# A change to a kernel

A Trainium2 kernel in raw Bass. Each change is traced through the code before it is run; then its result is given, and at the end why.

## The inputs

From the reference program:

~~~python
kernel_name = 'mk_prb_d1_jaxref_r8_8f213f'
~~~

The reference program's inputs, by name, type and shape:

~~~text
L0_attn_x: float32 [4, 1024, 128]
L0_attn_W_attn: float32 [384, 128]
L0_attn_W_proj: float32 [128, 128]
L0_attn_lora_attn_A: float32 [128, 64]
L0_attn_lora_attn_B: float32 [64, 384]
L0_attn_lora_proj_A: float32 [128, 64]
L0_attn_lora_proj_B: float32 [64, 128]
L0_attn_bn_gamma: float32 [384]
L0_attn_bn_beta: float32 [384]
L0_ffn_W_fc: float32 [512, 128]
L0_ffn_ln_w: float32 [512]
L0_ffn_ln_b: float32 [512]
L0_ffn_W_proj: float32 [128, 512]
~~~

## The kernel

This version passes the check below. Parts that the changes do not touch are left out, as marked.

~~~python
from contextlib import ExitStack
import concourse.bass as bass
from concourse import mybir
F32, F16, BF16 = mybir.dt.float32, mybir.dt.float16, mybir.dt.bfloat16
ALU = mybir.AluOpType
ACT = mybir.ActivationFunctionType
AXX = mybir.AxisListType.X
REDUCE_ABSMAX = bass.bass_isa.ReduceOp.absmax
P = 128
BATCH, T, C, R, H = 4, 1024, 128, 64, 512
TOKENS = BATCH * T
NT = TOKENS // P
GT = 4
NG = NT // GT
QT = T // P
HC = H // P
LN_EPS, BN_EPS, Q_EPS = 1e-5, 1e-5, 1e-6
XS = 16.0
MS = 16.0
ZS = 64.0
ES = 4096.0
SLOTS = 2
MASKED = -float(2 ** 36)
ORDER = [0, 2, 4, 6, 7, 5, 3, 1]
CHUNKS = [1 if i < GT else 2 for i in ORDER]
CHUNK0 = [sum(CHUNKS[:k]) for k in range(QT)]
BATCH_CHUNKS = sum(CHUNKS)
LN_BLOCKS = [(0, 4), (4, 8), (8, 16), (16, 24), (24, 32)]
LN_BLOCK_OF = [next(i for i, (a, b) in enumerate(LN_BLOCKS) if a <= GT * g < b) for g in range(NG)]
XN_SLOTS = 4
XT_BANKS = [5, 6]
ZT_BANKS = [2, 3, 5, 6]
W_FC, W_PF, W_QKV, W_QKVT, W_O, W_OT, W_COLS = 0, 512, 1024, 1408, 1792, 1920, 2048
N_COLS = 2 * HC + 6
L_AT, L_B, L_PAT, L_PB, L_END = 0, 128, 512, 640, 768
def block_kernel(nc, x_d, w_d, lora_d, out_d):
    x_v = x_d.rearrange("b (n p) c -> p (b n) c", p=P)
    out_v = out_d.rearrange("b (n p) c -> p (b n) c", p=P)
    with ExitStack() as ctx:
        def sb(name, shape, dt=F32):
            return ctx.enter_context(nc.sbuf_tensor(name, shape, dt))
        def sem(name):
            return ctx.enter_context(nc.semaphore(name))
        x_sb = sb("x_sb", [P, NT, C])
        w_sb = sb("w_sb", [P, W_COLS + N_COLS])
        lora_sb = sb("lora_sb", [R, L_END])
        ident = sb("ident", [P, P])
# ... lines 48 to 50 left out
        az = sb("az", [R, 3, 3 * C])
        neg_half = sb("neg_half", [P, 2 * GT])
# ... lines 53 to 61 left out
        table_in = sb("table_in", [P, 1])
        table_out = sb("table_out", [P, 2])
# ... lines 64 to 73 left out
        ffn_scale = sb("ffn_scale", [P, 2])
        wm = sb("wm", [P, 3, C])
        wmT = sb("wmT", [P, 3 * C])
        woT = sb("woT", [P, C])
        two_proj = sb("two_proj", [P, C])
        gram = sb("gram", [P, C + 1])
        bn_prod = sb("bn_prod", [P, C])
        bn = sb("bn", [P, 14, 3])
        wq_scaled = sb("wq_scaled", [P, C])
        wv_scaled = sb("wv_scaled", [P, C])
        bv_bc = sb("bv_bc", [P, P])
        amax = sb("amax", [P, 10])
        m_f = sb("m_f", [P, C + 1])
# ... lines 87 to 100 left out
        qT_hi = sb("qT_hi", [P, TOKENS], F16)
        qT_lo = sb("qT_lo", [P, TOKENS], F16)
        u_hi = sb("u_hi", [P, NT, C], F16)
# ... lines 104 to 112 left out
        banks = ctx.enter_context(nc.psum_tensor("banks", [P, 8, 512], F32))
# ... lines 114 to 117 left out
        wfc_in, w_in, lora_in = sem("wfc_in"), sem("w_in"), sem("lora_in")
        consts = sem("consts")
        dve_seq = sem("dve_seq")
        pool_seq = sem("pool_seq")
        wabs_done, thr_sum, table_ready = sem("wabs_done"), sem("thr_sum"), sem("table_ready")
        wq_fc_done, wq_pf_done = sem("wq_fc_done"), sem("wq_pf_done")
# ... lines 124 to 127 left out
        prep_mm, prep_wm, woT_done, two_mm, two_done = (
            sem("prep_mm"), sem("prep_wm"), sem("woT_done"), sem("two_mm"), sem("two_done"))
# ... lines 130 to 133 left out
        zT_done, zhi_done, zlo_done, f_done, fout_done, fadd_done = (
            sem("zT_done"), sem("zhi_done"), sem("zlo_done"), sem("f_done"), sem("fout_done"), sem("fadd_done"))
        gram_cp, bn_z, bn_arg, bn_pow, bn_w, m_mm = (
            sem("gram_cp"), sem("bn_z"), sem("bn_arg"), sem("bn_pow"), sem("bn_w"), sem("m_mm"))
        m_abs, m_all, m_split, bias_done = sem("m_abs"), sem("m_all"), sem("m_split"), sem("bias_done")
        q_mm, qhi_done, qlo_done = sem("q_mm"), sem("qhi_done"), sem("qlo_done")
        u_mm, uhi_done, ulo_done, badd_done = sem("u_mm"), sem("uhi_done"), sem("ulo_done"), sem("badd_done")
# ... lines 141 to 146 left out
        def wait(eng, semaphore, value):
            if not isinstance(value, int) or value > 0:
                eng.wait_ge(semaphore, value)
        class Sequence:
            def __init__(self, eng, semaphore):
                self.eng, self.semaphore, self.count = eng, semaphore, 0
            def mark(self, instruction):
                instruction.then_inc(self.semaphore, 1)
                self.count = self.count + 1
            def settle(self, running=0):
                self.eng.wait_ge(self.semaphore, self.count - running)
            def link(self, instruction):
                self.mark(instruction)
                self.settle()
        def tokens(n, k=1):
            return bass.ds(n * P, k * P)
        @block.sync
        def _(sp):
            for k, (first, end) in enumerate(LN_BLOCKS):
                if k == 3:
                    sp.dma_start(w_sb[:, W_FC:W_PF], w_d[:, W_FC:W_PF]).then_inc(wfc_in, 16)
                sp.dma_start(x_sb[:, first:end, :], x_v[:, first:end, :]).then_inc(x_in[k], 16)
            sp.dma_start(w_sb[:, W_PF:], w_d[:, W_PF:]).then_inc(w_in, 16)
            with sp.Fori(0, BATCH) as b:
                for k in range(QT):
                    row = bass.ds(QT * b + ORDER[k], 1)
                    sp.wait_ge(fin_done, QT * b + k + 1 + SLOTS)
                    sp.dma_start(out_v[:, row, :], x_sb[:, row, :]).then_inc(out_done, 16)
            sp.wait_ge(out_done, 16 * NT)
        @block.gpsimd
        def _(pool):
            seq = Sequence(pool, pool_seq)
            pool.sem_inc(fadd_done, SLOTS)
            nc.gpsimd.memset(table_in[:], 0.0).then_inc(table_ready, 1)
            seq.mark(nc.gpsimd.memset(neg_half[:], -0.5))
            seq.mark(nc.gpsimd.memset(ident[:], 0.0))
            seq.settle()
            nc.gpsimd.affine_select(out=ident[:], in_=ident[:], compare_op=ALU.not_equal, fill=1.0,
                                    base=0, pattern=[[-1, P]], channel_multiplier=1).then_inc(consts, 1)
            nc.gpsimd.memset(xn_ring[:, :, :, C:C + 1], 1.0).then_inc(consts, 1)
            nc.gpsimd.memset(ones[:], 1.0).then_inc(consts, 1)
            seq.mark(nc.gpsimd.memset(ident_bf[:], 0.0))
            seq.mark(nc.gpsimd.memset(mask_bf[:], 0.0))
            def ln_norm(k):
                first, end = LN_BLOCKS[k]
                block_tiles = slice(first, end)
                pool.wait_ge(ln_arg_done, k + 1)
                seq.link(nc.gpsimd.tensor_tensor(ln_r[:, block_tiles], ln_arg[:, block_tiles], neg_half[:, 0:end - first], ALU.pow))
                nc.gpsimd.tensor_tensor(ln_nb[:, block_tiles], ln_nmean[:, block_tiles], ln_r[:, block_tiles],
                                        ALU.mult).then_inc(ln_nb_done, 1)
                pool.wait_ge(ln_nb_done, k + 1)
                for g in range(first // GT, end // GT):
                    wait(pool, gram_done, g + 1 - XN_SLOTS)
                    n = GT * g + GT - 1
                    nc.gpsimd.tensor_scalar(xn_ring[:, g % XN_SLOTS, GT - 1, 0:C], x_sb[:, n, :], ln_r[:, n:n + 1],
                                            ln_nb[:, n:n + 1], ALU.mult, ALU.add).then_inc(xn_pool, 1)
            ln_norm(0)
            ln_norm(1)
            seq.mark(nc.gpsimd.memset(az[:], 0.0))
            ln_norm(2)
            ln_norm(3)
            ln_norm(4)
            def normalise(g, u):
                pool.wait_ge(farg_done, g + 1)
                seq.link(nc.gpsimd.tensor_tensor(f_r[:, u, 0, :], f_arg[:, u, 0, :], neg_half[:, 0:GT], ALU.pow))
                pool.wait_ge(fneg_done, 2 * (g + 1))
                nc.gpsimd.tensor_tensor(f_r[:, u, 1, :], f_r[:, u, 0, :], f_arg[:, u, 1, :], ALU.mult).then_inc(fr_done, 1)
                pool.wait_ge(fr_done, g + 1)
                for t in range(GT - 1):
                    nc.gpsimd.tensor_scalar(g_ring[:, u, t, :], g_ring[:, u, t, :], f_r[:, u, 0, t:t + 1],
                                            f_r[:, u, 1, t:t + 1], ALU.mult, ALU.add).then_inc(z_pool, 1)
            def f_add(g):
                pool.wait_ge(fout_done, g + 1)
                rows = x_sb[:, GT * g:GT * (g + 1), :].rearrange("p t c -> p (t c)")
                nc.gpsimd.tensor_tensor(rows, rows, f_out[:, g % 2, :], ALU.add).then_inc(fadd_done, 1)
            for g in range(NG):
                if g == 2:
                    pool.wait_ge(bn_arg, 1)
                    nc.gpsimd.tensor_tensor(bn[:, 5, :], bn[:, 4, :], neg_half[:, 0:3], ALU.pow).then_inc(bn_pow, 1)
                normalise(g, g % 2)
                if g == 0:
                    seq.settle()
                    pool.wait_ge(lora_in, 16)
                    for m in range(3):
                        spread = az[:, m, :].rearrange("r (i three) -> r i three", three=3)[:, :, m]
                        nc.gpsimd.tensor_copy(spread, lora_sb[:, L_AT:L_AT + C]).then_inc(consts, 1)
                    pool.wait_ge(lnw_red, 1)
                    nc.gpsimd.partition_all_reduce(lnw_abs[:, 1:2], lnw_abs[:, 0:1], P, REDUCE_ABSMAX).then_inc(lnw_all, 1)
                if g == 1:
                    pool.wait_ge(wq_pf_done, 1)
                    nc.gpsimd.tensor_copy(wq_pf32[:], wq_pf[:]).then_inc(pf32_done, 1)
                if g == 2:
                    nc.gpsimd.tensor_copy(lnb_bc[:], lnb_c.unsqueeze(2).broadcast_to([P, HC, P])).then_inc(lnb_done, 1)
                if g >= 3:
                    f_add(g - 3)
            f_add(NG - 3)
            pool.wait_ge(m_abs, 2)
            nc.gpsimd.partition_all_reduce(amax[:, 2:4], amax[:, 0:2], P, REDUCE_ABSMAX).then_inc(m_all, 1)
            nc.gpsimd.affine_select(out=ident_bf[:], in_=ident_bf[:], compare_op=ALU.not_equal, fill=1.0,
                                    base=0, pattern=[[-1, P]], channel_multiplier=1).then_inc(consts, 1)
            nc.gpsimd.affine_select(out=mask_bf[:], in_=mask_bf[:], compare_op=ALU.is_ge, fill=MASKED,
                                    base=0, pattern=[[-1, P]], channel_multiplier=1).then_inc(consts, 1)
            f_add(NG - 2)
            f_add(NG - 1)
            with pool.Fori(0, NG) as g:
                pool.wait_ge(fadd_done, g + 1 + SLOTS)
                pool.wait_ge(bias_done, GT)
                nc.gpsimd.tensor_tensor(x_sb[:, bass.ds(GT * g, GT), :], x_sb[:, bass.ds(GT * g, GT), :], bias4[:],
                                        ALU.add).then_inc(badd_done, 1)
            def exp_bias(b, k):
                n, par = QT * b + k, k % 2
                pool.wait_ge(max_done, n + 1)
                nc.gpsimd.tensor_tensor(nbias[:, par:par + 1], nmax[:, par:par + 1], amax[:, 8:9],
                                        ALU.mult).then_inc(nb_done, 1)
            def scale_sum(b, k):
                n, slot = QT * b + k, k % 4
                pool.wait_ge(exp_done, n + 1 + SLOTS)
                nc.gpsimd.tensor_tensor(rowsum_s[:, slot:slot + 1], rowsum[:, slot:slot + 1], amax[:, 7:8],
                                        ALU.mult).then_inc(sum_done, 1)
            exp_bias(0, 0)
            exp_bias(0, 1)
            def attend(b, last):
                for k in range(QT):
                    scale_sum(b, k)
                    if k + 2 < QT:
                        exp_bias(b, k + 2)
                    elif not last:
                        exp_bias(b + 1, k + 2 - QT)
# ... lines 275 to 278 left out
        def _(act):
            act.dma_start(lora_sb[:], lora_d[:, :]).then_inc(lora_in, 16)
            act.sem_inc(exp_done, SLOTS)
            act.wait_ge(table_ready, 1)
            nc.scalar.activation(table_out[:, 0:1], table_in[:], ACT.Gelu).then_inc(table_ready, 1)
            def weight_sum(k, col, arrived):
                act.wait_ge(arrived, 16)
                wait(act, wabs_done, k)
                nc.scalar.activation(abs_junk[:], w_sb[:, col:col + H], ACT.Abs, accum_out=wabs[:, k:k + 1]).then_inc(wabs_done, 1)
            def ln_norm(g):
                act.wait_ge(ln_nb_done, LN_BLOCK_OF[g] + 1)
                wait(act, gram_done, g + 1 - XN_SLOTS)
                for t in range(GT - 1):
                    n = GT * g + t
                    nc.scalar.activation(xn_ring[:, g % XN_SLOTS, t, 0:C], x_sb[:, n, :], ACT.Identity,
                                         bias=ln_nb[:, n:n + 1], scale=ln_r[:, n:n + 1]).then_inc(xn_act, 1)
            def x_hi(g):
                act.wait_ge(xT_done, g + 1)
                nc.scalar.activation(xT_hi[:, tokens(GT * g, GT)], banks[:, XT_BANKS[g % 2], :], ACT.Copy).then_inc(xhi_done, 1)
            def gelu(g, u, t):
                act.wait_ge(h_done, GT * g + t + 1)
                if t == 0:
                    wait(act, zT_done, HC * (g - 1))
                nc.scalar.activation(g_ring[:, u, t, :], banks[:, t % 2, :], ACT.Gelu, scale=1.0 / XS).then_inc(gelu_done, 1)
# ... lines 303 to 325 left out
            x_hi(7)
            def z_high(g, u):
                for c in range(HC):
                    act.wait_ge(zT_done, HC * g + c + 1)
                    if c == 0:
                        wait(act, f_done, g - 1)
                        act.wait_ge(lnw_done, 1)
                    nc.scalar.activation(z_hi[:, u, c, :], banks[:, ZT_BANKS[c], :], ACT.Copy,
                                         scale=lnw_s[:, c:c + 1]).then_inc(zhi_done, 1)
            def z_norm(g, u):
                act.wait_ge(fr_done, g + 1)
                nc.scalar.activation(g_ring[:, u, 3, :], g_ring[:, u, 3, :], ACT.Identity, bias=f_r[:, u, 1, 3:4],
                                     scale=f_r[:, u, 0, 3:4]).then_inc(z_act, 1)
            def f_scaled(g, u):
                act.wait_ge(f_done, g + 1)
                act.wait_ge(fadd_done, g - 1 + SLOTS)
                nc.scalar.activation(f_out[:, u, :], banks[:, 4, :], ACT.Copy, scale=ffn_scale[:, 0:1]).then_inc(fout_done, 1)
            def ffn_step(g, u):
                gelu(g, u, 0)
                gelu(g, u, 1)
                z_norm(g - 1, 1 - u)
                gelu(g, u, 2)
                gelu(g, u, 3)
                if not isinstance(g, int) or g >= 3:
                    f_scaled(g - 3, 1 - u)
                z_high(g - 1, 1 - u)
            z_norm(0, 0)
            act.wait_ge(prep_mm, 2)
            nc.scalar.activation(wmT[:], banks[:, 2, 0:3 * C], ACT.Copy).then_inc(prep_wm, 1)
            nc.scalar.activation(woT[:], banks[:, 3, 0:C], ACT.Copy).then_inc(woT_done, 1)
            gelu(1, 1, 2)
            gelu(1, 1, 3)
            act.wait_ge(prep_mm, 3)
            nc.scalar.activation(wm[:].rearrange("p j c -> p (j c)"), banks[:, 4, 0:3 * C], ACT.Copy).then_inc(prep_wm, 1)
            act.wait_ge(two_mm, 1)
            nc.scalar.activation(two_proj[:], banks[:, 3, 0:C], ACT.Copy).then_inc(two_done, 1)
            z_high(0, 0)
            ffn_step(2, 0)
            with act.Fori(1, 3) as p:
                ffn_step(2 * p + 1, 1)
                ffn_step(2 * p + 2, 0)
            ffn_step(7, 1)
            z_norm(7, 1)
            f_scaled(5, 1)
            act.wait_ge(m_abs, 2)
            for t in range(GT):
                nc.scalar.activation(bias4[:, t, :], banks[:, 7, 257:257 + C], ACT.Copy).then_inc(bias_done, 1)
            z_high(7, 1)
            nc.scalar.activation(table_out[:, 1:2], table_in[:], ACT.Exp).then_inc(table_ready, 1)
            f_scaled(6, 0)
            f_scaled(7, 1)
            act.wait_ge(m_split, 1)
            with act.Fori(0, NG // 2) as p:
                for u in range(2):
                    g = 2 * p + u
                    act.wait_ge(q_mm, g + 1)
                    nc.scalar.activation(qT_hi[:, tokens(GT * g, GT)], banks[:, 5 + 2 * u, :], ACT.Identity,
                                         bias=amax[:, 9:10]).then_inc(qhi_done, 1)
                    act.wait_ge(u_mm, g + 1)
                    nc.scalar.activation(u_hi[:, bass.ds(GT * g, GT), :], banks[:, 6 - 6 * u, :], ACT.Copy).then_inc(uhi_done, 1)
            def exps(b, k):
                n, par, slot, width = QT * b + k, k % 2, k % 4, P * (ORDER[k] + 1)
                act.wait_ge(nb_done, n + 1)
                transposed = CHUNK0[k - 1] if k else -CHUNKS[QT - 1]
                wait(act, eT_done, BATCH_CHUNKS * b + transposed + SLOTS)
                nc.scalar.activation(e_ring[:, par, 0:width],
                                     banks[:, 2 * par:2 * par + 2, :].rearrange("p a n -> p (a n)")[:, 0:width],
                                     ACT.Exp, bias=nbias[:, par:par + 1], scale=amax[:, 8:9],
                                     accum_out=rowsum[:, slot:slot + 1]).then_inc(exp_done, 1)
            def e_high(b, k):
                n, par, blocks = QT * b + k, k % 2, ORDER[k] + 1
                act.wait_ge(pv_done, n - 1 + SLOTS)
                for c in range(CHUNKS[k]):
                    j0, j1 = GT * c, min(GT * (c + 1), blocks)
                    act.wait_ge(eT_done, BATCH_CHUNKS * b + CHUNK0[k] + c + 1 + SLOTS)
                    nc.scalar.activation(eT_hi[:, par, j0:j1, :], banks[:, 5 + (CHUNK0[k] + c) % 2, 0:P * (j1 - j0)],
                                         ACT.Copy, scale=ES).then_inc(ehi_done, 1)
            exps(0, 0)
            exps(0, 1)
            e_high(0, 0)
            def attend(b, last):
                for k in range(QT):
                    if k + 1 < QT:
                        e_high(b, k + 1)
                    elif not last:
                        e_high(b + 1, 0)
                    if k + 2 < QT:
                        exps(b, k + 2)
                    elif not last:
                        exps(b + 1, k + 2 - QT)
# ... lines 416 to 419 left out
        def _(dve):
# ... lines 421 to 425 left out
            def ln_stats(n):
                nc.vector.bn_stats(ln_st[:, n, :], x_sb[:, n, :]).then_inc(ln_stats_done, 1)
# ... lines 428 to 447 left out
            def x_low(g):
                dve.wait_ge(xhi_done, g + 1)
                nc.vector.tensor_tensor(xT_lo[:, tokens(GT * g, GT)], banks[:, XT_BANKS[g % 2], :],
                                        xT_hi[:, tokens(GT * g, GT)], ALU.subtract).then_inc(xlo_done, 1)
# ... lines 452 to 456 left out
            def quantise(k, src, dst):
                seq.link(nc.vector.tensor_scalar(below[:], src, thr[:, 2 * k + 1:2 * k + 2], None, ALU.is_lt))
                return nc.vector.scalar_tensor_tensor(dst, src, thr[:, 2 * k:2 * k + 1], below[:], ALU.is_gt, ALU.subtract)
# ... lines 460 to 467 left out
            def negate(g, u, at):
                nc.vector.tensor_scalar(f_arg[:, u, 1, at], f_mv[:, u, at, 0], -1.0, None, ALU.mult).then_inc(fneg_done, 1)
            def f_stats(g, u):
                for t in range(GT):
                    dve.wait_ge(gelu_done, GT * g + t + 1)
                    if t == GT - 1:
                        seq.settle()
                    seq.mark(nc.vector.bn_stats(fst[:, u, t, :], g_ring[:, u, t, :]))
                for t in range(GT - 1):
                    seq.mark(nc.vector.bn_aggr(f_mv[:, u, t, :], fst[:, u, t, :]))
                seq.settle()
                negate(g, u, slice(0, GT - 1))
                seq.mark(nc.vector.bn_aggr(f_mv[:, u, GT - 1, :], fst[:, u, GT - 1, :]))
                seq.settle()
                negate(g, u, slice(GT - 1, GT))
                nc.vector.tensor_scalar(f_arg[:, u, 0, :], f_mv[:, u, :, 1], LN_EPS, None, ALU.add).then_inc(farg_done, 1)
            F_STATS = 2 * GT
# ... lines 485 to 489 left out
            threshold(0)
            quantise(0, w_sb[:, W_FC:W_FC + H], wq_fc[:]).then_inc(wq_fc_done, 1)
            x_low(2)
            ln_block(4, (3,))
            threshold(1)
            quantise(1, w_sb[:, W_PF:W_PF + H], wq_pf[:].rearrange("p k c -> p (k c)")).then_inc(wq_pf_done, 1)
            x_low(4)
            nc.vector.tensor_reduce(lnw_abs[:, 0:1], lnw_c, axis=AXX, op=ALU.max,
                                    apply_absolute_value=True).then_inc(lnw_red, 1)
            f_stats(0, 0)
            x_low(5)
            x_low(6)
            x_low(7)
            dve.wait_ge(gram_done, NG)
            nc.vector.tensor_copy(gram[:], banks[:, 7, 0:C + 1]).then_inc(gram_cp, 1)
            def z_low(g, u):
                wait(dve, f_done, g - 1)
                for c in range(HC):
                    dve.wait_ge(zhi_done, HC * g + c + 1)
                    nc.vector.scalar_tensor_tensor(z_lo[:, u, c, :], banks[:, ZT_BANKS[c], :], lnw_s[:, c:c + 1],
                                                   z_hi[:, u, c, :], ALU.mult, ALU.subtract).then_inc(zlo_done, 1)
            f_stats(1, 1)
            dve.wait_ge(lnw_all, 1)
            seq.link(nc.vector.tensor_scalar(ffn_scale[:, 0:1], lnw_abs[:, 1:2], 1.0 / ZS, 1e-30, ALU.mult, ALU.max))
            seq.link(nc.vector.reciprocal(ffn_scale[:, 1:2], ffn_scale[:, 0:1]))
            nc.vector.tensor_scalar(lnw_s[:], lnw_c, ffn_scale[:, 1:2], None, ALU.mult).then_inc(lnw_done, 1)
            z_low(0, 0)
            dve.wait_ge(bn_z, 1)
            dve.wait_ge(prep_wm, 2)
            zb = banks[:, 7, 0:3 * (C + 1)].rearrange("p (j c) -> p j c", j=3)
            for j in range(3):
                seq.link(nc.vector.tensor_tensor_reduce(out=bn_prod[:], in0=zb[:, j, 0:C], in1=wm[:, j, :], scale=1.0, scalar=0.0,
                                                        op0=ALU.mult, op1=ALU.add, accum_out=bn[:, 0, j:j + 1]))
            seq.link(nc.vector.tensor_scalar(bn[:, 1, :], zb[:, :, C], 1.0 / (XS * TOKENS), None, ALU.mult))
            seq.link(nc.vector.tensor_tensor(bn[:, 2, :], bn[:, 1, :], bn[:, 1, :], ALU.mult))
            seq.link(nc.vector.scalar_tensor_tensor(bn[:, 3, :], bn[:, 0, :], 1.0 / (XS * XS * TOKENS), bn[:, 2, :],
                                                    ALU.mult, ALU.subtract))
            nc.vector.tensor_scalar(bn[:, 4, :], bn[:, 3, :], 0.0, BN_EPS, ALU.max, ALU.add).then_inc(bn_arg, 1)
            f_stats(2, 0)
            z_low(1, 1)
            dve.wait_ge(bn_pow, 1)
            seq.link(nc.vector.tensor_tensor(bn[:, 6, :], gamma_c, bn[:, 5, :], ALU.mult))
            seq.link(nc.vector.tensor_tensor(bn[:, 7, :], bn[:, 1, :], bn[:, 6, :], ALU.mult))
            seq.link(nc.vector.tensor_tensor(bn[:, 8, :], beta_c, bn[:, 7, :], ALU.subtract))
            seq.mark(nc.vector.tensor_tensor(bn[:, 9, 0:1], bn[:, 6, 0:1], bn[:, 6, 1:2], ALU.mult))
            nc.vector.tensor_tensor(bn[:, 10, 0:1], bn[:, 8, 0:1], bn[:, 6, 1:2], ALU.mult).then_inc(bn_w, 1)
            nc.vector.tensor_scalar(wv_scaled[:], wm[:, 2, :], bn[:, 6, 2:3], None, ALU.mult).then_inc(bn_w, 1)
            nc.vector.tensor_copy(bv_bc[:], bn[:, 8, 2:3].broadcast_to([P, P])).then_inc(bn_w, 1)
            seq.settle()
            nc.vector.tensor_scalar(wq_scaled[:], wm[:, 0, :], bn[:, 9, 0:1], None, ALU.mult).then_inc(bn_w, 1)
            start = seq.count
            with dve.Fori(1, 3) as p:
# ... lines 542 to 551 left out
            seq.settle()
            nc.vector.tensor_reduce(amax[:, 0:1], m_f[:], axis=AXX, op=ALU.max, apply_absolute_value=True).then_inc(m_abs, 1)
            nc.vector.tensor_reduce(amax[:, 1:2], u_f[:], axis=AXX, op=ALU.max, apply_absolute_value=True).then_inc(m_abs, 1)
            z_low(6, 0)
            dve.wait_ge(m_all, 1)
# ... lines 557 to 570 left out
            seq.link(nc.vector.tensor_tensor(m_lo[:], m_f[:, 0:C], m_hi[:], ALU.subtract))
            nc.vector.tensor_tensor(u_lo_w[:], u_f[:], u_hi_w[:], ALU.subtract).then_inc(m_split, 1)
            z_low(7, 1)
            with dve.Fori(0, NG // 2) as p:
                for u in range(2):
                    g = 2 * p + u
                    dve.wait_ge(qhi_done, g + 1)
                    nc.vector.scalar_tensor_tensor(qT_lo[:, tokens(GT * g, GT)], banks[:, 5 + 2 * u, :], amax[:, 9:10],
                                                   qT_hi[:, tokens(GT * g, GT)], ALU.add, ALU.subtract).then_inc(qlo_done, 1)
                    dve.wait_ge(uhi_done, g + 1)
                    nc.vector.tensor_tensor(u_lo[:, bass.ds(GT * g, GT), :],
                                            banks[:, 6 - 6 * u, :].rearrange("p (t c) -> p t c", t=GT),
                                            u_hi[:, bass.ds(GT * g, GT), :], ALU.subtract).then_inc(ulo_done, 1)
            def row_max(b, k):
                n, par = QT * b + k, k % 2
                dve.wait_ge(s_done, n + 1)
                nc.vector.tensor_reduce(
                    nmax[:, par:par + 1],
                    banks[:, 2 * par:2 * par + 2, :].rearrange("p a n -> p (a n)")[:, 0:P * (ORDER[k] + 1)],
                    axis=AXX, op=ALU.max, negate=True).then_inc(max_done, 1)
            def e_low(b, k):
                n, par = QT * b + k, k % 2
                dve.wait_ge(pv_done, n - 1 + SLOTS)
                for c in range(CHUNKS[k]):
                    j0, j1 = GT * c, min(GT * (c + 1), ORDER[k] + 1)
# ... lines 596 to 600 left out
            def row_inverse(b, k):
                n, slot = QT * b + k, k % 4
                dve.wait_ge(sum_done, n + 1)
                seq.mark(nc.vector.reciprocal(rinv[:, slot:slot + 1], rowsum_s[:, slot:slot + 1]))
            def finish(b, k):
                n, slot = QT * b + k, k % 4
                seq.settle()
                dve.wait_ge(pv_done, n + 1 + SLOTS)
                dve.wait_ge(badd_done, 2 * (b + 1))
                row = x_sb[:, bass.ds(QT * b + ORDER[k], 1), :].rearrange("p o c -> p (o c)")
# ... lines 611 to 615 left out
            def attend(b, last):
                for k in range(QT):
                    row_inverse(b, k)
                    if k + 2 < QT:
                        row_max(b, k + 2)
                    elif not last:
                        row_max(b + 1, k + 2 - QT)
                    if k + 1 < QT:
                        e_low(b, k + 1)
                    elif not last:
                        e_low(b + 1, 0)
                    finish(b, k)
# ... lines 628 to 634 left out
        def _(pe):
# ... lines 636 to 638 left out
            def ln_products(g):
                slot = g % XN_SLOTS
                pe.wait_ge(xn_act, (GT - 1) * (g + 1))
                pe.wait_ge(xn_pool, g + 1)
                wait(pe, xlo_done, g - 1)
                for t in range(GT):
                    last = nc.tensor.transpose(banks[:, XT_BANKS[g % 2], tokens(t)], xn_ring[:, slot, t, 0:C], ident[:])
                last.then_inc(xT_done, 1)
                for t in range(GT):
                    last = mm(banks[:, 7, 0:C + 1], xn_ring[:, slot, t, 0:C], xn_ring[:, slot, t, :],
                              start=(g == 0 and t == 0), stop=(g == NG - 1 and t == GT - 1))
                last.then_inc(gram_done, 1)
            def ffn_up(g, tiles):
                for t in tiles:
                    n = GT * g + t
                    wait(pe, gelu_done, n - 1)
                    if t in (0, 2):
                        pe.wait_ge(xlo_done, g + 1)
                    mm(banks[:, t % 2, :], xT_hi[:, tokens(n)], wq_fc[:], start=True, stop=False)
                    mm(banks[:, t % 2, :], xT_lo[:, tokens(n)], wq_fc[:], start=False, stop=True).then_inc(h_done, 1)
            pe.wait_ge(consts, 3)
            ln_products(0)
            ln_products(1)
            ln_products(2)
            pe.wait_ge(wabs_done, 1)
            mm(banks[:, 4, 0:1], ones[:], wabs[:, 0:1], start=True, stop=True).then_inc(thr_sum, 1)
            ln_products(3)
            ln_products(4)
            pe.wait_ge(wabs_done, 2)
            pe.wait_ge(wq_fc_done, 1)
            mm(banks[:, 4, 0:1], ones[:], wabs[:, 1:2], start=True, stop=True).then_inc(thr_sum, 1)
            ffn_up(0, (0, 1))
            ln_products(5)
            ffn_up(0, (2, 3))
            ln_products(6)
            ffn_up(1, (0, 1))
            ln_products(7)
            pe.wait_ge(w_in, 16)
            pe.wait_ge(lora_in, 16)
            pe.wait_ge(consts, 6)
            for m in range(3):
                mm(banks[:, 2, 0:3 * C], lora_sb[:, L_B + C * m:L_B + C * (m + 1)], az[:, m, :], start=(m == 0), stop=False)
            mm(banks[:, 2, 0:3 * C], ident[:], w_sb[:, W_QKVT:W_QKVT + 3 * C], start=False, stop=True).then_inc(prep_mm, 1)
            mm(banks[:, 3, 0:C], lora_sb[:, L_PB:L_PB + C], lora_sb[:, L_PAT:L_PAT + C], start=True, stop=False)
            mm(banks[:, 3, 0:C], ident[:], w_sb[:, W_OT:W_OT + C], start=False, stop=True).then_inc(prep_mm, 1)
            ffn_up(1, (2, 3))
            pe.wait_ge(prep_wm, 1)
            pe.wait_ge(wq_pf_done, 1)
            for j in range(3):
                last = nc.tensor.transpose(banks[:, 4, tokens(j)], wmT[:, tokens(j)], ident[:])
            last.then_inc(prep_mm, 1)
            pe.wait_ge(woT_done, 1)
            mm(banks[:, 3, 0:C], w_sb[:, W_O:W_O + C], woT[:], start=True, stop=True).then_inc(two_mm, 1)
            pe.wait_ge(gram_cp, 1)
            for j in range(3):
                last = mm(banks[:, 7, (C + 1) * j:(C + 1) * (j + 1)], wmT[:, C * j:C * (j + 1)], gram[:], start=True, stop=True)
            last.then_inc(bn_z, 1)
            def z_transposes(g, u):
                pe.wait_ge(z_pool, 3 * (g + 1))
                pe.wait_ge(z_act, g + 1)
                for c in range(HC):
                    wait(pe, zlo_done, HC * (g - 1) + c + 1)
                    for t in range(GT):
                        last = nc.tensor.transpose(banks[:, ZT_BANKS[c], tokens(t)], g_ring[:, u, t, tokens(c)], ident[:])
                    last.then_inc(zT_done, 1)
            def ffn_down(g, u):
                pe.wait_ge(zlo_done, HC * (g + 1))
                wait(pe, fout_done, g)
                for t in range(GT):
                    for c in range(HC):
                        mm(banks[:, 4, tokens(t)], z_hi[:, u, c, tokens(t)], wq_pf[:, c, :], start=(c == 0), stop=False)
                        last = mm(banks[:, 4, tokens(t)], z_lo[:, u, c, tokens(t)], wq_pf[:, c, :],
                                  start=False, stop=(c == HC - 1))
                last.then_inc(f_done, 1)
            def ffn_step(g, u):
                ffn_up(g, (2, 3))
                z_transposes(g - 1, 1 - u)
                ffn_up(g + 1, (0, 1))
                ffn_down(g - 2, u)
            pe.wait_ge(xlo_done, NG)
            pe.wait_ge(two_done, 1)
            pe.wait_ge(prep_wm, 2)
            z_transposes(0, 0)
            ffn_up(2, (0, 1))
            ffn_step(2, 0)
            with pe.Fori(1, 3) as p:
                ffn_step(2 * p + 1, 1)
                ffn_step(2 * p + 2, 0)
            ffn_up(7, (2, 3))
            pe.wait_ge(bn_w, 4)
            pe.wait_ge(pf32_done, 1)
            pe.wait_ge(lnb_done, 1)
            mm(banks[:, 7, 0:C], wq_scaled[:], wm[:, 1, :], start=True, stop=True)
            mm(banks[:, 7, C:C + 1], wm[:, 1, :], bn[:, 10, 0:1], start=True, stop=True)
            mm(banks[:, 7, C + 1:2 * C + 1], wv_scaled[:], two_proj[:], start=True, stop=True)
            mm(banks[:, 7, 257:257 + C], bv_bc[:], two_proj[:], start=True, stop=False)
            for c in range(HC):
                last = mm(banks[:, 7, 257:257 + C], lnb_bc[:, c, :], wq_pf32[:, c, :], start=False, stop=(c == HC - 1))
            last.then_inc(m_mm, 1)
            z_transposes(6, 0)
            ffn_down(5, 1)
            z_transposes(7, 1)
            ffn_down(6, 0)
            ffn_down(7, 1)
            pe.wait_ge(m_split, 1)
            pe.wait_ge(bias_done, GT)
            with pe.Fori(0, NG // 2) as p:
                for u in range(2):
                    g = 2 * p + u
                    xs = tokens(GT * g, GT)
                    q_bank = banks[:, 5 + 2 * u, :]
                    pe.wait_ge(qlo_done, g - 1 + SLOTS)
                    pe.wait_ge(ulo_done, g - 1 + SLOTS)
                    mm(q_bank, m_hi[:], xT_hi[:, xs], start=True, stop=False)
                    mm(q_bank, m_hi[:], xT_lo[:, xs], start=False, stop=False)
                    mm(q_bank, m_lo[:], xT_hi[:, xs], start=False, stop=True).then_inc(q_mm, 1)
                    for t in range(GT):
                        n, to = GT * g + t, banks[:, 6 - 6 * u, tokens(t)]
                        mm(to, xT_hi[:, tokens(n)], u_hi_w[:], start=True, stop=False)
                        mm(to, xT_hi[:, tokens(n)], u_lo_w[:], start=False, stop=False)
                        last = mm(to, xT_lo[:, tokens(n)], u_hi_w[:], start=False, stop=True)
                    last.then_inc(u_mm, 1)
            pe.wait_ge(qlo_done, NG + SLOTS)
            pe.wait_ge(ulo_done, NG + SLOTS)
            def scores(b, k):
                n, par, width = QT * b + k, k % 2, P * (ORDER[k] + 1)
                pe.wait_ge(exp_done, n - 1 + SLOTS)
                for c in range(CHUNKS[k]):
                    lo, hi = 512 * c, min(512 * (c + 1), width)
                    to, keys = banks[:, 2 * par + c, 0:hi - lo], bass.ds(T * b + lo, hi - lo)
                    query = tokens(QT * b + ORDER[k])
                    diagonal = c == CHUNKS[k] - 1
                    mm(to, qT_hi[:, query], xT_hi[:, keys], start=True, stop=False)
                    mm(to, qT_hi[:, query], xT_lo[:, keys], start=False, stop=False)
                    last = mm(to, qT_lo[:, query], xT_hi[:, keys], start=False, stop=not diagonal)
                    if diagonal:
                        last = mm(banks[:, 2 * par + c, hi - lo - P:hi - lo], ident_bf[:], mask_bf[:], start=False, stop=True)
                last.then_inc(s_done, 1)
            def transpose_probs(b, k):
                n, par = QT * b + k, k % 2
                pe.wait_ge(exp_done, n + 1 + SLOTS)
                for c in range(CHUNKS[k]):
                    chunk = CHUNK0[k] + c
                    pe.wait_ge(elo_done, BATCH_CHUNKS * b + chunk - 1 + SLOTS)
                    for j in range(GT * c, min(GT * (c + 1), ORDER[k] + 1)):
                        last = nc.tensor.transpose(banks[:, 5 + chunk % 2, tokens(j - GT * c)], e_ring[:, par, tokens(j)],
                                                   ident[:])
                    last.then_inc(eT_done, 1)
            def attend_values(b, k):
                n, par, blocks = QT * b + k, k % 2, ORDER[k] + 1
                pe.wait_ge(elo_done, BATCH_CHUNKS * b + CHUNK0[k] + CHUNKS[k] + SLOTS)
                pe.wait_ge(fin_done, n - 1 + SLOTS)
                to = banks[:, 4 + 3 * par, 0:C]
                for j in range(blocks):
# ... lines 793 to 796 left out
                    last = mm(to, eT_lo[:, par, j, :], vh, start=False, stop=(j == blocks - 1))
                last.then_inc(pv_done, 1)
            pe.wait_ge(consts, 8)
            scores(0, 0)
            scores(0, 1)
            transpose_probs(0, 0)
            def attend(b, last):
                for k in range(QT):
                    if k + 2 < QT:
                        scores(b, k + 2)
                    elif not last:
                        scores(b + 1, k + 2 - QT)
                    if k + 1 < QT:
                        transpose_probs(b, k + 1)
                    elif not last:
                        transpose_probs(b + 1, 0)
                    attend_values(b, k)
# ... lines 814 to 816 left out
def kernel(L0_attn_x, L0_attn_W_attn, L0_attn_W_proj, L0_attn_lora_attn_A, L0_attn_lora_attn_B, L0_attn_lora_proj_A,
# ... lines 818 to 821 left out
    def rows_to_partitions(a):
        return a.reshape(-1, P, a.shape[-1]).transpose(1, 0, 2).reshape(P, -1)
# ... lines 824 to 834 left out
    ins = [nc.dram_tensor(n, v.shape, mybir.dt.from_np(v.dtype), kind="ExternalInput").ap() for n, v in arrays.items()]
    out = nc.dram_tensor("out_dram", a["x"].shape, F32, kind="ExternalOutput").ap()
# ... lines 837 to 840 left out
~~~

## The check

Each version is built for the chip and then run in the instruction-level simulator with its race detector on. The run must end, and the outputs must be finite and agree with the reference within bounds. A version can fail by a data race, a semaphore race, a deadlock, NaN or inf, wrong values, a read of memory that it has not written, or a refusal by the build. The simulator fills memory that was never written with NaN and refuses most reads of bytes that still belong to an earlier tile. The race detector takes semaphore waits and drains, with what follows from them, as order. Queue order serves between TensorE's matmuls and transposes, except in the row-tile case below; on another engine it does not order a compute instruction's write after an earlier compute instruction's read, whatever the distance. It also counts as data races, when nothing orders them, two engines on one PSUM bank and 32-partition quadrant, reads included; two matmuls from different row tiles of one tiling mode into one bank and quadrant; and two Pool instructions in which different Q7 cores both read or both write the same 16 partitions, the cores being counted from each operand's start partition. A wait on an engine's compute instruction covers its earlier compute instructions. Most reads of SBUF or PSUM bytes last written under another tensor's name are refused, padding included.

## Change 1, to the kernel above

~~~diff
--- before.py
+++ after.py
@@ -30,6 +30,8 @@
 XN_SLOTS = 4
 XT_BANKS = [5, 6]
 ZT_BANKS = [2, 3, 5, 6]
+Q_BANKS, U_BANKS = [0, 1], [7, 2]
+WARM_UP = 10
 W_FC, W_PF, W_QKV, W_QKVT, W_O, W_OT, W_COLS = 0, 512, 1024, 1408, 1792, 1920, 2048
 N_COLS = 2 * HC + 6
 L_AT, L_B, L_PAT, L_PB, L_END = 0, 128, 512, 640, 768
@@ -77,7 +79,7 @@
         woT = sb("woT", [P, C])
         two_proj = sb("two_proj", [P, C])
         gram = sb("gram", [P, C + 1])
-        bn_prod = sb("bn_prod", [P, C])
+        bn_prod = sb("bn_prod", [P, 3, C])
         bn = sb("bn", [P, 14, 3])
         wq_scaled = sb("wq_scaled", [P, C])
         wv_scaled = sb("wv_scaled", [P, C])
@@ -204,6 +206,11 @@
             ln_norm(1)
             seq.mark(nc.gpsimd.memset(az[:], 0.0))
             ln_norm(2)
+            seq.settle()
+            pool.wait_ge(lora_in, 16)
+            for m in range(3):
+                spread = az[:, m, :].rearrange("r (i three) -> r i three", three=3)[:, :, m]
+                nc.gpsimd.tensor_copy(spread, lora_sb[:, L_AT:L_AT + C]).then_inc(consts, 1)
             ln_norm(3)
             ln_norm(4)
             def normalise(g, u):
@@ -220,39 +227,37 @@
                 rows = x_sb[:, GT * g:GT * (g + 1), :].rearrange("p t c -> p (t c)")
                 nc.gpsimd.tensor_tensor(rows, rows, f_out[:, g % 2, :], ALU.add).then_inc(fadd_done, 1)
             for g in range(NG):
-                if g == 2:
-                    pool.wait_ge(bn_arg, 1)
-                    nc.gpsimd.tensor_tensor(bn[:, 5, :], bn[:, 4, :], neg_half[:, 0:3], ALU.pow).then_inc(bn_pow, 1)
                 normalise(g, g % 2)
                 if g == 0:
-                    seq.settle()
-                    pool.wait_ge(lora_in, 16)
-                    for m in range(3):
-                        spread = az[:, m, :].rearrange("r (i three) -> r i three", three=3)[:, :, m]
-                        nc.gpsimd.tensor_copy(spread, lora_sb[:, L_AT:L_AT + C]).then_inc(consts, 1)
                     pool.wait_ge(lnw_red, 1)
                     nc.gpsimd.partition_all_reduce(lnw_abs[:, 1:2], lnw_abs[:, 0:1], P, REDUCE_ABSMAX).then_inc(lnw_all, 1)
                 if g == 1:
                     pool.wait_ge(wq_pf_done, 1)
                     nc.gpsimd.tensor_copy(wq_pf32[:], wq_pf[:]).then_inc(pf32_done, 1)
                 if g == 2:
+                    pool.wait_ge(bn_arg, 1)
+                    nc.gpsimd.tensor_tensor(bn[:, 5, :], bn[:, 4, :], neg_half[:, 0:3], ALU.pow).then_inc(bn_pow, 1)
                     nc.gpsimd.tensor_copy(lnb_bc[:], lnb_c.unsqueeze(2).broadcast_to([P, HC, P])).then_inc(lnb_done, 1)
                 if g >= 3:
                     f_add(g - 3)
-            f_add(NG - 3)
             pool.wait_ge(m_abs, 2)
             nc.gpsimd.partition_all_reduce(amax[:, 2:4], amax[:, 0:2], P, REDUCE_ABSMAX).then_inc(m_all, 1)
+            f_add(NG - 3)
             nc.gpsimd.affine_select(out=ident_bf[:], in_=ident_bf[:], compare_op=ALU.not_equal, fill=1.0,
                                     base=0, pattern=[[-1, P]], channel_multiplier=1).then_inc(consts, 1)
             nc.gpsimd.affine_select(out=mask_bf[:], in_=mask_bf[:], compare_op=ALU.is_ge, fill=MASKED,
                                     base=0, pattern=[[-1, P]], channel_multiplier=1).then_inc(consts, 1)
-            f_add(NG - 2)
-            f_add(NG - 1)
-            with pool.Fori(0, NG) as g:
+            def bias_add(g):
                 pool.wait_ge(fadd_done, g + 1 + SLOTS)
                 pool.wait_ge(bias_done, GT)
                 nc.gpsimd.tensor_tensor(x_sb[:, bass.ds(GT * g, GT), :], x_sb[:, bass.ds(GT * g, GT), :], bias4[:],
                                         ALU.add).then_inc(badd_done, 1)
+            with pool.Fori(0, NG - 2) as g:
+                bias_add(g)
+            f_add(NG - 2)
+            f_add(NG - 1)
+            bias_add(NG - 2)
+            bias_add(NG - 1)
             def exp_bias(b, k):
                 n, par = QT * b + k, k % 2
                 pool.wait_ge(max_done, n + 1)
@@ -351,15 +356,15 @@
                 z_high(g - 1, 1 - u)
             z_norm(0, 0)
             act.wait_ge(prep_mm, 2)
-            nc.scalar.activation(wmT[:], banks[:, 2, 0:3 * C], ACT.Copy).then_inc(prep_wm, 1)
-            nc.scalar.activation(woT[:], banks[:, 3, 0:C], ACT.Copy).then_inc(woT_done, 1)
+            nc.scalar.activation(wmT[:], banks[:, 4, 0:3 * C], ACT.Copy).then_inc(prep_wm, 1)
+            nc.scalar.activation(woT[:], banks[:, 4, 3 * C:4 * C], ACT.Copy).then_inc(woT_done, 1)
             gelu(1, 1, 2)
             gelu(1, 1, 3)
+            z_high(0, 0)
             act.wait_ge(prep_mm, 3)
-            nc.scalar.activation(wm[:].rearrange("p j c -> p (j c)"), banks[:, 4, 0:3 * C], ACT.Copy).then_inc(prep_wm, 1)
+            nc.scalar.activation(wm[:].rearrange("p j c -> p (j c)"), banks[:, 7, 0:3 * C], ACT.Copy).then_inc(prep_wm, 1)
             act.wait_ge(two_mm, 1)
-            nc.scalar.activation(two_proj[:], banks[:, 3, 0:C], ACT.Copy).then_inc(two_done, 1)
-            z_high(0, 0)
+            nc.scalar.activation(two_proj[:], banks[:, 7, 3 * C:4 * C], ACT.Copy).then_inc(two_done, 1)
             ffn_step(2, 0)
             with act.Fori(1, 3) as p:
                 ffn_step(2 * p + 1, 1)
@@ -370,19 +375,23 @@
             act.wait_ge(m_abs, 2)
             for t in range(GT):
                 nc.scalar.activation(bias4[:, t, :], banks[:, 7, 257:257 + C], ACT.Copy).then_inc(bias_done, 1)
+            nc.scalar.activation(table_out[:, 1:2], table_in[:], ACT.Exp).then_inc(table_ready, 1)
             z_high(7, 1)
-            nc.scalar.activation(table_out[:, 1:2], table_in[:], ACT.Exp).then_inc(table_ready, 1)
-            f_scaled(6, 0)
-            f_scaled(7, 1)
-            act.wait_ge(m_split, 1)
-            with act.Fori(0, NG // 2) as p:
+            def q_u_high(p):
                 for u in range(2):
                     g = 2 * p + u
                     act.wait_ge(q_mm, g + 1)
-                    nc.scalar.activation(qT_hi[:, tokens(GT * g, GT)], banks[:, 5 + 2 * u, :], ACT.Identity,
+                    nc.scalar.activation(qT_hi[:, tokens(GT * g, GT)], banks[:, Q_BANKS[u], :], ACT.Identity,
                                          bias=amax[:, 9:10]).then_inc(qhi_done, 1)
                     act.wait_ge(u_mm, g + 1)
-                    nc.scalar.activation(u_hi[:, bass.ds(GT * g, GT), :], banks[:, 6 - 6 * u, :], ACT.Copy).then_inc(uhi_done, 1)
+                    nc.scalar.activation(u_hi[:, bass.ds(GT * g, GT), :], banks[:, U_BANKS[u], :], ACT.Copy).then_inc(uhi_done, 1)
+            act.wait_ge(m_split, 1)
+            with act.Fori(0, 2) as p:
+                q_u_high(p)
+            f_scaled(6, 0)
+            f_scaled(7, 1)
+            with act.Fori(2, NG // 2) as p:
+                q_u_high(p)
             def exps(b, k):
                 n, par, slot, width = QT * b + k, k % 2, k % 4, P * (ORDER[k] + 1)
                 act.wait_ge(nb_done, n + 1)
@@ -514,18 +523,18 @@
             seq.link(nc.vector.reciprocal(ffn_scale[:, 1:2], ffn_scale[:, 0:1]))
             nc.vector.tensor_scalar(lnw_s[:], lnw_c, ffn_scale[:, 1:2], None, ALU.mult).then_inc(lnw_done, 1)
             z_low(0, 0)
+            f_stats(2, 0)
             dve.wait_ge(bn_z, 1)
             dve.wait_ge(prep_wm, 2)
-            zb = banks[:, 7, 0:3 * (C + 1)].rearrange("p (j c) -> p j c", j=3)
+            zb = banks[:, 4, 0:3 * (C + 1)].rearrange("p (j c) -> p j c", j=3)
             for j in range(3):
-                seq.link(nc.vector.tensor_tensor_reduce(out=bn_prod[:], in0=zb[:, j, 0:C], in1=wm[:, j, :], scale=1.0, scalar=0.0,
+                seq.mark(nc.vector.tensor_tensor_reduce(out=bn_prod[:, j, :], in0=zb[:, j, 0:C], in1=wm[:, j, :], scale=1.0, scalar=0.0,
                                                         op0=ALU.mult, op1=ALU.add, accum_out=bn[:, 0, j:j + 1]))
             seq.link(nc.vector.tensor_scalar(bn[:, 1, :], zb[:, :, C], 1.0 / (XS * TOKENS), None, ALU.mult))
             seq.link(nc.vector.tensor_tensor(bn[:, 2, :], bn[:, 1, :], bn[:, 1, :], ALU.mult))
             seq.link(nc.vector.scalar_tensor_tensor(bn[:, 3, :], bn[:, 0, :], 1.0 / (XS * XS * TOKENS), bn[:, 2, :],
                                                     ALU.mult, ALU.subtract))
             nc.vector.tensor_scalar(bn[:, 4, :], bn[:, 3, :], 0.0, BN_EPS, ALU.max, ALU.add).then_inc(bn_arg, 1)
-            f_stats(2, 0)
             z_low(1, 1)
             dve.wait_ge(bn_pow, 1)
             seq.link(nc.vector.tensor_tensor(bn[:, 6, :], gamma_c, bn[:, 5, :], ALU.mult))
@@ -575,11 +584,11 @@
                 for u in range(2):
                     g = 2 * p + u
                     dve.wait_ge(qhi_done, g + 1)
-                    nc.vector.scalar_tensor_tensor(qT_lo[:, tokens(GT * g, GT)], banks[:, 5 + 2 * u, :], amax[:, 9:10],
+                    nc.vector.scalar_tensor_tensor(qT_lo[:, tokens(GT * g, GT)], banks[:, Q_BANKS[u], :], amax[:, 9:10],
                                                    qT_hi[:, tokens(GT * g, GT)], ALU.add, ALU.subtract).then_inc(qlo_done, 1)
                     dve.wait_ge(uhi_done, g + 1)
                     nc.vector.tensor_tensor(u_lo[:, bass.ds(GT * g, GT), :],
-                                            banks[:, 6 - 6 * u, :].rearrange("p (t c) -> p t c", t=GT),
+                                            banks[:, U_BANKS[u], :].rearrange("p (t c) -> p t c", t=GT),
                                             u_hi[:, bass.ds(GT * g, GT), :], ALU.subtract).then_inc(ulo_done, 1)
             def row_max(b, k):
                 n, par = QT * b + k, k % 2
@@ -656,6 +665,9 @@
                         pe.wait_ge(xlo_done, g + 1)
                     mm(banks[:, t % 2, :], xT_hi[:, tokens(n)], wq_fc[:], start=True, stop=False)
                     mm(banks[:, t % 2, :], xT_lo[:, tokens(n)], wq_fc[:], start=False, stop=True).then_inc(h_done, 1)
+            pe.wait_ge(consts, 1)
+            for _ in range(WARM_UP):
+                mm(banks[:, 0, 0:P], ident[:], ident[:], start=True, stop=True)
             pe.wait_ge(consts, 3)
             ln_products(0)
             ln_products(1)
@@ -673,26 +685,16 @@
             ln_products(6)
             ffn_up(1, (0, 1))
             ln_products(7)
+            ffn_up(1, (2, 3))
             pe.wait_ge(w_in, 16)
             pe.wait_ge(lora_in, 16)
             pe.wait_ge(consts, 6)
+            pe.wait_ge(wq_pf_done, 1)
             for m in range(3):
-                mm(banks[:, 2, 0:3 * C], lora_sb[:, L_B + C * m:L_B + C * (m + 1)], az[:, m, :], start=(m == 0), stop=False)
-            mm(banks[:, 2, 0:3 * C], ident[:], w_sb[:, W_QKVT:W_QKVT + 3 * C], start=False, stop=True).then_inc(prep_mm, 1)
-            mm(banks[:, 3, 0:C], lora_sb[:, L_PB:L_PB + C], lora_sb[:, L_PAT:L_PAT + C], start=True, stop=False)
-            mm(banks[:, 3, 0:C], ident[:], w_sb[:, W_OT:W_OT + C], start=False, stop=True).then_inc(prep_mm, 1)
-            ffn_up(1, (2, 3))
-            pe.wait_ge(prep_wm, 1)
-            pe.wait_ge(wq_pf_done, 1)
-            for j in range(3):
-                last = nc.tensor.transpose(banks[:, 4, tokens(j)], wmT[:, tokens(j)], ident[:])
-            last.then_inc(prep_mm, 1)
-            pe.wait_ge(woT_done, 1)
-            mm(banks[:, 3, 0:C], w_sb[:, W_O:W_O + C], woT[:], start=True, stop=True).then_inc(two_mm, 1)
-            pe.wait_ge(gram_cp, 1)
-            for j in range(3):
-                last = mm(banks[:, 7, (C + 1) * j:(C + 1) * (j + 1)], wmT[:, C * j:C * (j + 1)], gram[:], start=True, stop=True)
-            last.then_inc(bn_z, 1)
+                mm(banks[:, 4, 0:3 * C], lora_sb[:, L_B + C * m:L_B + C * (m + 1)], az[:, m, :], start=(m == 0), stop=False)
+            mm(banks[:, 4, 0:3 * C], ident[:], w_sb[:, W_QKVT:W_QKVT + 3 * C], start=False, stop=True).then_inc(prep_mm, 1)
+            mm(banks[:, 4, 3 * C:4 * C], lora_sb[:, L_PB:L_PB + C], lora_sb[:, L_PAT:L_PAT + C], start=True, stop=False)
+            mm(banks[:, 4, 3 * C:4 * C], ident[:], w_sb[:, W_OT:W_OT + C], start=False, stop=True).then_inc(prep_mm, 1)
             def z_transposes(g, u):
                 pe.wait_ge(z_pool, 3 * (g + 1))
                 pe.wait_ge(z_act, g + 1)
@@ -716,16 +718,29 @@
                 ffn_up(g + 1, (0, 1))
                 ffn_down(g - 2, u)
             pe.wait_ge(xlo_done, NG)
-            pe.wait_ge(two_done, 1)
-            pe.wait_ge(prep_wm, 2)
             z_transposes(0, 0)
             ffn_up(2, (0, 1))
-            ffn_step(2, 0)
+            pe.wait_ge(prep_wm, 1)
+            pe.wait_ge(gram_cp, 1)
+            for j in range(3):
+                last = nc.tensor.transpose(banks[:, 7, tokens(j)], wmT[:, tokens(j)], ident[:])
+            last.then_inc(prep_mm, 1)
+            pe.wait_ge(woT_done, 1)
+            mm(banks[:, 7, 3 * C:4 * C], w_sb[:, W_O:W_O + C], woT[:], start=True, stop=True).then_inc(two_mm, 1)
+            for j in range(3):
+                last = mm(banks[:, 4, (C + 1) * j:(C + 1) * (j + 1)], wmT[:, C * j:C * (j + 1)], gram[:], start=True, stop=True)
+            last.then_inc(bn_z, 1)
+            ffn_up(2, (2, 3))
+            z_transposes(1, 1)
+            ffn_up(3, (0, 1))
+            pe.wait_ge(bn_arg, 1)
+            ffn_down(0, 0)
             with pe.Fori(1, 3) as p:
                 ffn_step(2 * p + 1, 1)
                 ffn_step(2 * p + 2, 0)
             ffn_up(7, (2, 3))
             pe.wait_ge(bn_w, 4)
+            pe.wait_ge(two_done, 1)
             pe.wait_ge(pf32_done, 1)
             pe.wait_ge(lnb_done, 1)
             mm(banks[:, 7, 0:C], wq_scaled[:], wm[:, 1, :], start=True, stop=True)
@@ -738,26 +753,32 @@
             z_transposes(6, 0)
             ffn_down(5, 1)
             z_transposes(7, 1)
-            ffn_down(6, 0)
-            ffn_down(7, 1)
-            pe.wait_ge(m_split, 1)
-            pe.wait_ge(bias_done, GT)
-            with pe.Fori(0, NG // 2) as p:
+            def q_u(p):
                 for u in range(2):
                     g = 2 * p + u
                     xs = tokens(GT * g, GT)
-                    q_bank = banks[:, 5 + 2 * u, :]
+                    q_bank = banks[:, Q_BANKS[u], :]
                     pe.wait_ge(qlo_done, g - 1 + SLOTS)
-                    pe.wait_ge(ulo_done, g - 1 + SLOTS)
                     mm(q_bank, m_hi[:], xT_hi[:, xs], start=True, stop=False)
                     mm(q_bank, m_hi[:], xT_lo[:, xs], start=False, stop=False)
                     mm(q_bank, m_lo[:], xT_hi[:, xs], start=False, stop=True).then_inc(q_mm, 1)
+                    pe.wait_ge(ulo_done, g - 1 + SLOTS)
+                    if u == 1:
+                        pe.wait_ge(zlo_done, HC * (NG - 1) + 1)
                     for t in range(GT):
-                        n, to = GT * g + t, banks[:, 6 - 6 * u, tokens(t)]
+                        n, to = GT * g + t, banks[:, U_BANKS[u], tokens(t)]
                         mm(to, xT_hi[:, tokens(n)], u_hi_w[:], start=True, stop=False)
                         mm(to, xT_hi[:, tokens(n)], u_lo_w[:], start=False, stop=False)
                         last = mm(to, xT_lo[:, tokens(n)], u_hi_w[:], start=False, stop=True)
                     last.then_inc(u_mm, 1)
+            pe.wait_ge(m_split, 1)
+            pe.wait_ge(bias_done, GT)
+            with pe.Fori(0, 2) as p:
+                q_u(p)
+            ffn_down(6, 0)
+            ffn_down(7, 1)
+            with pe.Fori(2, NG // 2) as p:
+                q_u(p)
             pe.wait_ge(qlo_done, NG + SLOTS)
             pe.wait_ge(ulo_done, NG + SLOTS)
             def scores(b, k):
@@ -800,6 +821,7 @@
             scores(0, 0)
             scores(0, 1)
             transpose_probs(0, 0)
+            pe.wait_ge(fout_done, NG)
             def attend(b, last):
                 for k in range(QT):
                     if k + 2 < QT:
~~~

### Trace

**Step 1. The diff in order.**
- Constants: `Q_BANKS` is [0, 1], `U_BANKS` is [7, 2], `WARM_UP` is 10. `bn_prod` grows to [P, 3, C].
- Pool: the `az` spread copies move between `ln_norm(2)` and `ln_norm(3)`; `bn_pow` moves after `normalise(2)`; the `m_all` reduce precedes `f_add(5)`; the bias adds are split 6 + 2 around `f_add(6)` and `f_add(7)`.
- ACT: `wmT` and `woT` read bank 4; `z_high(0, 0)` moves up; `wm` and `two_proj` read bank 7; the q/u loop is split 2 + 2 around `f_scaled(6)` and `f_scaled(7)`.
- DVE: `f_stats(2, 0)` comes before the BN block; `zb` reads bank 4; three reduces are marked rather than linked; q/u use the new banks.
- PE: ten warm-up matmuls in bank 0; `ffn_up(1, (2, 3))` earlier; prep sums in bank 4; wm transposes and the two_proj product in bank 7; the BN product in bank 4; q/u split; a new `fout_done` wait of NG before the attention loop.

**Step 2. Warm-up.** Is `ident` written? The first `consts` increment is on the `affine_select` that finishes it, and all `consts` increments come from Pool. Bank 0 is next written by PE in `ffn_up(0)`, and ACT reads it only after `h_done`. Nothing is open here.

**Step 3. `az` on Pool.** The memset of `az` is marked, and `seq.settle()` waits for the full count before the copies. `lora_in` comes from an ACT DMA issued first. `consts` goes 3, then 6, then 8, as the PE waits of 3, 6 and 8 expect.

**Step 4. Bank 4 in prep.** Could the prep matmuls meet DVE's reading of the threshold sum? `threshold` is left out, but `wq_pf_done` follows `threshold(1)` on DVE and PE now waits on it first. The `wmT` sum occupies columns 0:384 and the `woT` sum 384:512. ACT waits `prep_mm` 2, so both groups have ended before it reads. The second `start=True` clears written-bits of the whole bank, but the first group is already complete. PE returns to bank 4 for `bn_z` only after `woT_done`, which covers both ACT reads.

**Step 5. Does moving `ffn_up(1, (2, 3))` block anything?** Tiles n=6 and n=7 wait for `gelu_done` 5 and 6, gelus of g=1, t=0 and 1; those lie in ACT's left-out lines before `z_norm(0, 0)`, since only t=2 and 3 are printed after it. ACT then waits `prep_mm` 2, which PE reaches without needing `gelu(1, 1, 2)`. No cycle is visible.

**Step 6. Bank 7 after `gram_cp`.** PE waits `gram_cp` 1, so DVE has read the Gram sum. Then PE runs:
`last = nc.tensor.transpose(banks[:, 7, tokens(j)], wmT[:, tokens(j)], ident[:])` for j = 0, 1, 2, with `last.then_inc(prep_mm, 1)`, making `prep_mm` 3.
Next are `pe.wait_ge(woT_done, 1)` and `mm(banks[:, 7, 3 * C:4 * C], w_sb[:, W_O:W_O + C], woT[:], start=True, stop=True).then_inc(two_mm, 1)`.

ACT runs `act.wait_ge(prep_mm, 3)` and then reads `banks[:, 7, 0:3 * C]` into `wm`. It waits `two_mm` only after that.

Question: what orders the `wm` read against the two_proj matmul? ACT's wait on `prep_mm` 3 covers the transposes, not the later matmul. PE's wait on `woT_done` covers the `woT` copy, which precedes the `wm` read in ACT's queue, and not that read. The increment that would cover it, `prep_wm` 2, is no longer waited on by PE; the diff removes `pe.wait_ge(prep_wm, 2)`, and that wait stood after the matmul anyway.

Is there an indirect path? Between `woT` and `wm`, ACT runs `gelu(1, 1, 2)`, `gelu(1, 1, 3)` and `z_high(0, 0)`. They wait on `h_done` 7 and 8, `zT_done` 1 to 4 and `lnw_done`. PE signals the first two before the transposes into bank 7, and `lnw_done` needs DVE's `f_stats(1, 1)` and Pool's `lnw_all`, neither of which needs `two_mm`. In the other direction PE waits for nothing after `woT_done`. So neither direction has an edge.

The columns are disjoint (0:384 against 384:512), but the bank and all four quadrants are shared. The Trainium skill's PSUM page says a TensorE write and a ScalarE read in one bank and quadrant collide even at disjoint columns, with no arbitration. Before the change these were bank 4 and bank 3. The suspicion stands: a PSUM bank conflict.

**Step 7. `two_proj` and `zb`.** ACT reads `two_proj` after `two_mm`; PE's next write to bank 7 waits `two_done`. DVE reads bank 4 after `bn_z`, and PE's `ffn_down(0, 0)` waits `bn_arg`, which follows every `zb` read on DVE. Closed by `pe.wait_ge(bn_arg, 1)`.

**Step 8. Cycle check for `bn_arg`.** DVE's `f_stats(2, 0)` needs `gelu_done` 12, hence `h_done` 12 from `ffn_up(2, (2, 3))`, which PE issues after `bn_z` and before the `bn_arg` wait. ACT reaches `gelu(2, 0, 3)` after `z_norm(1, 1)`, which needs `fr_done` 2. PE's `z_transposes(1, 1)` needs `zlo_done` 1 to 4 from `z_low(0, 0)`, which DVE runs before `f_stats(2, 0)`. Pool waits `bn_arg` after `normalise(2)`, whose `farg_done` 3 is earlier on DVE. All can proceed.

**Step 9. DVE reduces.** The three reduces write separate `bn_prod` rows and separate `bn[:, 0, j]`; the `link` on `bn[:, 1, :]` settles all marks before `bn[:, 0, :]` is read.

**Step 10. Split q/u.** Bank 7 is free after `bias_done` 4, and bank 2 after `zlo_done` 29, waited on at u=1. Banks 0 and 1 were last read by `gelu(7)`, which precedes `z_transposes(7, 1)` through its z waits. First trip g=0: the SLOTS offset lets it start; g=2 waits `qlo_done` 3, so g=0 is drained. ACT does two trips, then `f_scaled(6)` with `f_done` 7 from `ffn_down(6, 0)`, placed likewise on PE. `f_scaled(7)` needs `fadd_done` 8, reached after six adds plus 2 give 8 at `f_add(5)`. Pool's loop, g=0..5, waits at most 8, so it does not hang.

**Step 11. Attention.** Bank 4 is reused by `attend_values` (partly left out) after `pe.wait_ge(fout_done, NG)`, which covers the last ACT read.

**Step 12. Weighing.** The only open fault is step 6: ACT's `wm` read and PE's two_proj matmul on bank 7 have no order on any schedule, even though ACT's intervening work makes the matmul likely to finish first in time. Between two engines the detector takes only waits and drains, with what follows from them, as order and counts same-bank accesses, so it is expected to report a data race there. No deadlock or wrong value is expected before it.

Verdict before the run: it fails with a data race (chance of passing: 7 in 100).

### Result

The version failed with a data race.

~~~text
PsumBankConflict: PSUM bank conflict (core 0): Activation READ(banks) and the earlier PE WRITE(banks) both use PSUM bank 7, partitions 0-31, and nothing orders them: the earlier instruction is PE instruction #122 and engine Activation is only synchronized with PE instructions through #121.
Prior Instruction I-1945 :  PE Matmult wait:S[woT_done]>=1 out=[dt.float32@banks_set+3968:[[4096, 128], [1, 128]]] in=[dt.float32@woT_set:[[128, 128], [1, 128]], dt.float32@w_sb_set+1792:[[2062, 128], [1, 128]]] start_tensor_calc=True stop_tensor_calc=True tile_size=(128, 128) tile_position=(0, 0)  update:S[two_mm]++1
Current Instruction I-562 : ACT Activation wait:S[prep_mm]>=3 out=[dt.float32@wm_set:[[384, 128], [1, 384]]] in=[dt.float32@banks_set+3584:[[4096, 128], [1, 384]], 0, 1, 0] func=ActivationFunctionType.Copy  update:S[prep_wm]++1
~~~

## Trying a fix

Step 6 found it. In the message, PE #122 is the `two_proj` product, which updates `two_mm`; Activation's `wm` read of bank 7 waits only for `prep_mm` 3 and so knows PE through #121. A repair must order the two; waiting for `two_mm` before the read does so without holding up PE.

~~~diff
--- before.py
+++ after.py
@@ -363,6 +363,6 @@
             z_high(0, 0)
             act.wait_ge(prep_mm, 3)
+            act.wait_ge(two_mm, 1)
             nc.scalar.activation(wm[:].rearrange("p j c -> p (j c)"), banks[:, 7, 0:3 * C], ACT.Copy).then_inc(prep_wm, 1)
-            act.wait_ge(two_mm, 1)
             nc.scalar.activation(two_proj[:], banks[:, 7, 3 * C:4 * C], ACT.Copy).then_inc(two_done, 1)
             ffn_step(2, 0)
~~~

Both Activation reads of bank 7 now follow `two_mm`, and PE's next write there waits for `two_done`. The product needs only `woT_done`, raised earlier on Activation, so no cycle arises. Its `start=True` clears bits, not the transposed data, and its columns are disjoint. The remaining risk is a second fault in the split q/u part or behind left-out lines; the printed waits on banks 0, 1, 2, 4 and 7 appear to hold. Chance of passing: 83 in 100.

The patched version passed the check.

The pass confirms the order on bank 7 and shows no further fault in the check; the patched version was not run on a chip. The patch cures the fault. It gives up only the overlap of the `wm` copy with the `two_proj` product, which was the fault itself. Another place to mend is PE, with a wait for `prep_wm` 2 before that product; no run tested it. The try says that a repair must order the two, which is too strict: giving one of the two results another bank, free at that time, would also remove this conflict by the rule, and no run tested that either.

## Why change 1 failed

The rule, from the check's text and the Trainium skill's PSUM page, goes by bank and 32-partition quadrant, not by address, so disjoint columns do not help. In the earlier passing kernel `wm` came from bank 4 and `two_proj` from bank 3.

A run on a chip could go wrong: by the PSUM page, a TensorE write overlapping a ScalarE read raises `PSUM_COLLISION`, and the read mostly returns wrong data. Whether the two overlap in time on a chip was not run.

The trace in hindsight. The forecast was right, and step 6, which decided it, holds. Step 4 (`threshold`), step 5 (ACT's earlier gelus) and step 11 (`attend_values`) touch left-out lines, and step 10 takes the starting SLOTS of `qlo_done` from lines not printed. The patched version's pass settles, in the simulator, the deadlock and bank questions of steps 5, 8, 10 and 11; the trace named no second fault, and none showed.

To carry over. When a change packs results that had separate PSUM banks into one bank, check that any two accesses to that bank by different engines that share a 32-partition quadrant are ordered, reads included, even at disjoint columns.
